# A change to a kernel

A Trainium2 kernel in raw Bass. Each change is traced through the code before it is run; then its result is given, and at the end why.

## The inputs

From the reference program:

~~~python
kernel_name = 'mk_prb_d1_jaxref_r8_0ee447'
~~~

The reference program's inputs, by name, type and shape:

~~~text
L0_attn_hidden_states: float32 [8, 256, 512]
L0_attn_Wq: float32 [4096, 512]
L0_attn_bq: float32 [4096]
L0_attn_Wk: float32 [1024, 512]
L0_attn_bk: float32 [1024]
L0_attn_Wv: float32 [1024, 512]
L0_attn_bv: float32 [1024]
L0_attn_Wo: float32 [512, 4096]
L0_attn_M: float32 [8, 128, 128]
L0_attn_z: float32 [8, 128]
L0_ffn_w: int8 [512, 512]
L0_ffn_w_scale: float32 [512, 512]
L0_ffn_b: float32 [512]
~~~

## The kernel

This version passes the check below. Parts that the changes do not touch are left out, as marked.

~~~python
from contextlib import ExitStack
import concourse.bass as bass
from concourse import mybir
F32 = mybir.dt.float32
F32R = mybir.dt.float32r
BF16 = mybir.dt.bfloat16
I8 = mybir.dt.int8
I32 = mybir.dt.int32
ALU = mybir.AluOpType
ACT = mybir.ActivationFunctionType
AX = mybir.AxisListType
LN_EPS = 1e-5
DEN_EPS = 1e-6
def retrieval_and_dense(nc, x_d, xT_d, WqT_d, bq_d, WoT_d, MT_d, z_d, w_d, wscale_d, b_d, out_d):
    P = 128
    T, _, HID = x_d.shape
    G, D = z_d.shape
    R, K, _, E = WqT_d.shape
# ... lines 19 to 28 stand in the diff
    with ExitStack() as ctx:
        def sb(name, shape, dt=F32):
            return ctx.enter_context(nc.sbuf_tensor(name, shape, dt))
        def bank(name):
            return ctx.enter_context(nc.psum_tensor(name, [P, 512], F32))
        def sem(name):
            return ctx.enter_context(nc.semaphore(name))
# ... lines 36 to 43 stand in the diff
        wd_lo = sb("wd_lo", [P, K, HID], F32R)
        P_hi = sb("P_hi", [P, G, HID], F32R)
        P_lo = sb("P_lo", [P, G, HID], F32R)
        Wo_sum = sb("Wo_sum", [P, 2, HID])
        MT = sb("MT", [P, G, D])
        bq_b = sb("bq_b", [P, E])
# ... lines 50 to 59 stand in the diff
        neg_half = sb("neg_half", [P, 1])
        stats = sb("stats", [P, 2, 6])
        meanvar = sb("meanvar", [P, T, 2])
        vareps = sb("vareps", [P, T])
        rstd = sb("rstd", [P, T])
        den = sb("den", [P, G])
        den_e = sb("den_e", [P, G])
        rden = sb("rden", [P, 2, G])
        warm_b = sb("warm_b", [P, HID], BF16)
# ... lines 69 to 93 stand in the diff
        warm_set = sem("warm_set")
        consts_set = sem("consts_set")
        stats_set = sem("stats_set")
        meanvar_ready = sem("meanvar_ready")
        vareps_ready = sem("vareps_ready")
        rstd_ready = sem("rstd_ready")
        mean_filled = sem("mean_filled")
        mean_copied = sem("mean_copied")
        xc_by_dve = sem("xc_by_dve")
        xc_by_pool = sem("xc_by_pool")
        xT_hi_ready = sem("xT_hi_ready")
        xT_lo_ready = sem("xT_lo_ready")
        wq_hi_ready = sem("wq_hi_ready")
        wq_lo_by_dve = sem("wq_lo_by_dve")
        wq_lo_by_pool = sem("wq_lo_by_pool")
        w_cast = sem("w_cast")
        wd_by_pool = sem("wd_by_pool")
        wd_by_dve = sem("wd_by_dve")
        wd_hi_ready = sem("wd_hi_ready")
        wd_lo_ready = sem("wd_lo_ready")
# ... lines 114 to 120 left out
        q_filled = sem("q_filled")
# ... lines 122 to 124 left out
        s_ready = sem("s_ready")
        sz_ready = sem("sz_ready")
        den_ready = sem("den_ready")
# ... lines 128 to 131 left out
        dense_filled = sem("dense_filled")
        dense_added = sem("dense_added")
# ... lines 134 to 143 left out
            else:
                eng.wait_ge(dve_pairs, DVE_HEADS.index(g) + 1)
        def wait_summed(eng, g):
            if g in POOL_HEADS:
                eng.wait_ge(pool_summed, POOL_HEADS.index(g) + 1)
            else:
# ... lines 150 to 167 stand in the diff
                        wait_pairs(sp, old)
                    else:
# ... lines 170 to 206 stand in the diff
                    wait_summed(sp, n // 2)
                load_x(t)
                load_xT(t)
                if t >= 10:
                    sp.wait_ge(attn_added, t - 9)
                    sp.dma_start(out_d[t - 10], x[:, t - 10, :]).then_inc(stored, 16)
            for t in range(T - 10, T - 1):
                sp.wait_ge(attn_added, t + 1)
                sp.dma_start(out_d[t], x[:, t, :]).then_inc(stored, 16)
            for c in range(2):
                cols = slice(c * HID // 2, (c + 1) * HID // 2)
                sp.wait_ge(attn_added, T + c)
                sp.dma_start(out_d[T - 1][:, cols], x[:, T - 1, cols]).then_inc(stored, 16)
            sp.wait_ge(stored, 16 * (T + 1))
        @block.gpsimd
        def _(pool):
            def rstd_of(t):
                pool.wait_ge(vareps_ready, t + 1)
                nc.gpsimd.tensor_tensor(rstd[:, t:t + 1], vareps[:, t:t + 1], neg_half[:], ALU.pow
                                        ).then_inc(rstd_ready, 1)
            def center(t):
                pool.wait_ge(mean_copied, t - 1)
                pool.wait_ge(xT_in[t], 16)
                nc.gpsimd.tensor_tensor(xT[:, t % XRING, :, :], xT[:, t % XRING, :, :],
# ... lines 231 to 243 stand in the diff
                first, second = stage(2 * g), stage(2 * g + 1)
                pool.wait_ge(stage_in[2 * g % SLOTS], 16 * (2 * g // SLOTS + 1))
                pool.wait_ge(stage_in[(2 * g + 1) % SLOTS], 16 * ((2 * g + 1) // SLOTS + 1))
                nc.gpsimd.tensor_tensor(first, first, second, ALU.add).then_inc(pool_pairs, 1)
                pool.wait_ge(pool_pairs, i + 1)
                if g >= 2:
                    pool.wait_ge(P_filled, g - 1)
                nc.gpsimd.tensor_tensor(Wo_sum[:, g % 2, :], first[:, :HID], first[:, HID:], ALU.add
                                        ).then_inc(pool_summed, 1)
# ... lines 253 to 260 stand in the diff
                    pool.wait_ge(b_in, 16)
                pool.wait_ge(dense_added, t + 1)
                nc.gpsimd.tensor_tensor(x[:, t, :], x[:, t, :], b_b[:], ALU.add).then_inc(b_added, 1)
            nc.gpsimd.memset(neg_half[:], -0.5).then_inc(consts_set, 1)
            nc.gpsimd.memset(ident[:], 0.0).then_inc(consts_set, 1)
# ... lines 266 to 310 stand in the diff
                act.wait_ge(mean_filled, t + 1)
                if t >= 4:
# ... lines 313 to 346 stand in the diff
            def copy_P_hi(g):
                act.wait_ge(P_filled, g + 1)
                nc.scalar.activation(P_hi[:, g, :], attn_ps[g % 2][:], ACT.Copy).then_inc(P_hi_ready, 1)
            def make_a(t):
                act.wait_ge(rden_ready, t + 1)
                act.wait_ge(sz_ready, 2 * t + 2)
                for g in range(G):
                    a_g = sbuf_s[:, t % SRING, g * D:(g + 1) * D]
                    last = nc.scalar.activation(a_g, a_g, ACT.Copy, scale=rden[:, t % 2, g:g + 1])
                last.then_inc(a_ready, 1)
            def copy_aT_hi(t):
                for h in range(2):
                    act.wait_ge(aT_filled, 2 * t + h + 1)
                    if t >= 2:
# ... lines 361 to 416 stand in the diff
        @block.vector
        def _(dve):
            def statistics(t):
                dve.wait_ge(x_in[t], 16)
                if t >= 2:
                    dve.wait_ge(meanvar_ready, t - 1)
                nc.vector.bn_stats(stats[:, t % 2, :], x[:, t, :]).then_inc(stats_set, 1)
            def mean_and_variance(t):
                dve.wait_ge(stats_set, t + 1)
                nc.vector.bn_aggr(meanvar[:, t, :], stats[:, t % 2, :]).then_inc(meanvar_ready, 1)
            def variance_eps(t):
                dve.wait_ge(meanvar_ready, t + 1)
                nc.vector.tensor_scalar_add(vareps[:, t:t + 1], meanvar[:, t, 1:2], LN_EPS).then_inc(vareps_ready, 1)
            def moments(t):
# ... lines 431 to 456 stand in the diff
                dve.wait_ge(wd_hi_ready, j + 1)
                nc.vector.tensor_tensor(wd_lo[:, ks, :], wd_raw[:, ks, :], wd_hi[:, ks, :].bitcast(F32), ALU.subtract
                                        ).then_inc(wd_lo_ready, 1)
            def sum_wo(g):
                i = DVE_HEADS.index(g)
                first, second = stage(2 * g), stage(2 * g + 1)
                dve.wait_ge(stage_in[2 * g % SLOTS], 16 * (2 * g // SLOTS + 1))
                dve.wait_ge(stage_in[(2 * g + 1) % SLOTS], 16 * ((2 * g + 1) // SLOTS + 1))
                nc.vector.tensor_tensor(first, first, second, ALU.add).then_inc(dve_pairs, 1)
                dve.wait_ge(dve_pairs, i + 1)
                if g >= 2:
                    dve.wait_ge(P_filled, g - 1)
                nc.vector.tensor_tensor(Wo_sum[:, g % 2, :], first[:, :HID], first[:, HID:], ALU.add
                                        ).then_inc(dve_summed, 1)
            def split_P_lo(g):
                dve.wait_ge(P_hi_ready, g + 1)
                nc.vector.tensor_tensor(P_lo[:, g, :], attn_ps[g % 2][:], P_hi[:, g, :].bitcast(F32), ALU.subtract
                                        ).then_inc(P_lo_ready, 1)
            def add_bias(t, h):
                if t == 0 and h == 0:
                    dve.wait_ge(bq_in, 16)
                if h == 0:
                    dve.wait_ge(rstd_ready, t + 1)
                    if t >= SRING:
                        dve.wait_ge(aT_filled, 2 * (t - SRING) + 2)
                dve.wait_ge(q_filled, 2 * t + h + 1)
                nc.vector.scalar_tensor_tensor(sbuf_s[:, t % SRING, halves(h)], q_bank(t, h)[:], rstd[:, t:t + 1],
                                               bq_b[:, halves(h)], ALU.mult, ALU.add).then_inc(q_biased, 1)
# ... lines 485 to 495 stand in the diff
                dve.wait_ge(den_e_ready, t + 1)
                if t >= 2:
                    dve.wait_ge(a_ready, t - 1)
# ... lines 499 to 505 stand in the diff
                    dve.wait_ge(aT_hi_ready, 2 * t + h + 1)
                    if t >= 2:
                        dve.wait_ge(attn_filled, t - 1)
                    gs = slice(h * GH, (h + 1) * GH)
                    nc.vector.tensor_tensor(aT_lo[:, t % 2, gs, :].rearrange("p g r -> p (g r)"), aT_ps[h][:],
                                            aT_hi[:, t % 2, gs, :].rearrange("p g r -> p (g r)").bitcast(F32),
                                            ALU.subtract).then_inc(aT_lo_ready, 1)
            def add_attn(t):
                dve.wait_ge(attn_filled, t + 1)
                dve.wait_ge(b_added, t + 1)
                nc.vector.tensor_tensor(x[:, t, :], attn_ps[t % 2][:], x[:, t, :], ALU.add).then_inc(attn_added, 1)
# ... lines 517 to 599 stand in the diff
                if t + 2 < T:
                    split_aT_lo(t + 2)
            for c in range(2):
                cols = slice(c * HID // 2, (c + 1) * HID // 2)
                dve.wait_ge(attn_filled, T + c)
                dve.wait_ge(b_added, T)
                nc.vector.tensor_tensor(x[:, T - 1, cols], last_attn_ps(c), x[:, T - 1, cols], ALU.add
                                        ).then_inc(attn_added, 1)
        @block.tensor
        def _(pe):
            def three_passes(out, x_hi, x_lo, w_hi, w_lo, start, stop):
                nc.tensor.matmul(out, x_hi, w_hi, start=start, stop=False)
                nc.tensor.matmul(out, x_hi, w_lo, start=False, stop=False)
                return nc.tensor.matmul(out, x_lo, w_hi, start=False, stop=stop)
# ... lines 614 to 639 stand in the diff
                if g == 0:
                    pe.wait_ge(M_in, 16)
                wait_summed(pe, g)
                if g < 2:
                    pe.wait_ge(q_biased, 3 + g)
                else:
                    pe.wait_ge(P_lo_ready, g - 1)
                nc.tensor.matmul(attn_ps[g % 2][:], MT[:, g, :], Wo_sum[:, g % 2, :], start=True, stop=True
                                 ).then_inc(P_filled, 1)
# ... lines 649 to 655 stand in the diff
                        last = nc.tensor.transpose(aT_ps[h][:, i * P:(i + 1) * P],
                                                   sbuf_s[:, t % SRING, g * D:(g + 1) * D], ident[:])
                    last.then_inc(aT_filled, 1)
            def product_attn(t):
                pe.wait_ge(P_lo_ready, G)
                if t >= 2:
                    pe.wait_ge(attn_added, t - 1)
                for g in range(G):
                    if g % GH == 0:
                        pe.wait_ge(aT_lo_ready, 2 * t + g // GH + 1)
                    last = three_passes(attn_ps[t % 2][:], aT_hi[:, t % 2, g, :], aT_lo[:, t % 2, g, :],
                                        P_hi[:, g, :], P_lo[:, g, :], g == 0, g == G - 1)
                last.then_inc(attn_filled, 1)
            pe.wait_ge(warm_set, 2)
            for i in range(3):
                nc.tensor.matmul(dense_ps[:], warm_r[:, 0:P], warm_r, start=True, stop=True)
            for i in range(4):
                nc.tensor.matmul(aT_ps[i % 2][:], warm_r[:, 0:P], warm_r, start=True, stop=True)
            for i in range(4):
# ... lines 675 to 728 stand in the diff
                product_attn(t)
                if t + 2 < T:
                    transpose_a(t + 2)
            for c in range(2):
                cols = slice(c * HID // 2, (c + 1) * HID // 2)
                for g in range(G):
                    if c == 0 and g % GH == 0:
                        pe.wait_ge(aT_lo_ready, 2 * (T - 1) + g // GH + 1)
                    if c == 0 and g == 0:
                        pe.wait_ge(attn_added, T - 2)
                    last = three_passes(last_attn_ps(c), aT_hi[:, (T - 1) % 2, g, :], aT_lo[:, (T - 1) % 2, g, :],
                                        P_hi[:, g, cols], P_lo[:, g, cols], g == 0, g == G - 1)
                last.then_inc(attn_filled, 1)
def kernel(**inputs):
# ... lines 743 to 747 left out
    laid_out = {
        "x": tiles,
        "xT": tiles.reshape(16, 128, 4, 128).transpose(0, 3, 2, 1).reshape(16, 128, 512),
# ... lines 751 to 770 left out
~~~

## The check

Each version is built for the chip and then run in the instruction-level simulator with its race detector on. The run must end, and the outputs must be finite and agree with the reference within bounds. A version can fail by a data race, a semaphore race, a deadlock, NaN or inf, wrong values, a read of memory that it has not written, or a refusal by the build. The simulator fills memory that was never written with NaN and refuses most reads of bytes that still belong to an earlier tile.

## Change 1, to the kernel above

~~~diff
--- before.py
+++ after.py
@@ -19,10 +19,12 @@
     HALF = E // 2
     GH = G // 2
     SLOTS = 6
+    OWN_SLOT = 3
     FIRST_ALIASED = T - 2 * (SLOTS - 1)
     LEAD = 5
-    SRING = 5
+    SRING = 6
     XRING = 4
+    HRING = 3
     POOL_HEADS = (0, 2, 4, 6)
     DVE_HEADS = (1, 3, 5, 7)
     assert P == D and HID == 512 and HALF == 512 and R == 4 and T == 16 and G == 8 and K == 4
@@ -36,8 +38,8 @@
         x = sb("x", [P, T, HID])
         stage_own = sb("stage_own", [P, 2 * HID])
         xT = sb("xT", [P, XRING, K, P])
-        xT_hi = sb("xT_hi", [P, 2, K, P], F32R)
-        xT_lo = sb("xT_lo", [P, 2, K, P], F32R)
+        xT_hi = sb("xT_hi", [P, HRING, K, P], F32R)
+        xT_lo = sb("xT_lo", [P, HRING, K, P], F32R)
         WqT_hi = sb("WqT_hi", [P, K, E], F32R)
         WqT_lo = sb("WqT_lo", [P, K, E], F32R)
         wd_hi = sb("wd_hi", [P, K, HID], F32R)
@@ -50,10 +52,9 @@
         z_b = sb("z_b", [P, E])
         b_b = sb("b_b", [P, HID])
         sbuf_s = sb("s", [P, SRING, E])
-        ebuf = sb("ebuf", [P, 2, E])
+        e_and_sz = sb("e_and_sz", [P, 2, E])
         aT_hi = sb("aT_hi", [P, 2, G, P], F32R)
         aT_lo = sb("aT_lo", [P, 2, G, P], F32R)
-        wd_raw = sb("wd_raw", [P, K, HID])
         w_words = sb("w_words", [P, K, HID // 4], I32)
         mean_b = sb("mean_b", [P, 2, P])
         ident = sb("ident", [P, P])
@@ -69,25 +70,35 @@
         warm_r = P_hi[:, 0, :]
         w_i8 = w_words[:].bitcast(I8)
         WqT_raw = sbuf_s[:, 0:K, :]
-        w_f32 = ebuf[:].rearrange("p r (a n) -> p (r a) n", n=HID)
+        ebuf = e_and_sz[:, 0, :]
+        szbuf = e_and_sz[:, 1, :]
+        w_f32 = e_and_sz[:].rearrange("p r (a n) -> p (r a) n", n=HID)
+        wd_raw = x[:, T - K:, :]
         def stage(n):
             s = n % SLOTS
-            if s == SLOTS - 1:
+            if s == OWN_SLOT:
                 return stage_own[:]
-            t = FIRST_ALIASED + 2 * s
+            t = FIRST_ALIASED + 2 * (s if s < OWN_SLOT else s - 1)
             return x[:, t:t + 2, :].rearrange("p t c -> p (t c)")
         q_ps = [bank("q0_ps"), bank("q1_ps")]
         dense_ps = bank("dense_ps")
         aT_ps = [bank("aT0_ps"), bank("aT1_ps")]
         attn_ps = [bank("attn0_ps"), bank("attn1_ps")]
         mean_ps = bank("mean_ps")
+        def last_piece_in(t):
+            i = (t - FIRST_ALIASED) // 2
+            s = i if i < OWN_SLOT else i + 1
+            return max(n for n in range(2 * G) if n % SLOTS == s)
+        def dense_bank(t):
+            return [dense_ps, aT_ps[0], aT_ps[1]][t] if t < 3 else dense_ps
         def q_bank(t, h):
             return attn_ps[h] if t == 1 else q_ps[h]
         def last_attn_ps(c):
             return [attn_ps[(T - 1) % 2], q_ps[0]][c][:, 0:HID // 2]
         x_in = [sem(f"x_in{t}") for t in range(T)]
         xT_in = [sem(f"xT_in{t}") for t in range(T)]
-        wq_in = [sem(f"wq_in{k}") for k in range(K)]
+        wq_first_in = [sem(f"wq_first_in{h}") for h in range(2)]
+        wq_in = [sem(f"wq_in{k}") for k in range(1, K)]
         stage_in = [sem(f"stage_in{s}") for s in range(SLOTS)]
         w_in, wscale_in, bq_in, z_in, b_in, M_in = (
             sem(n) for n in ("w_in", "wscale_in", "bq_in", "z_in", "b_in", "M_in"))
@@ -150,18 +161,24 @@
                 eng.wait_ge(dve_summed, DVE_HEADS.index(g) + 1)
         def halves(h):
             return slice(h * HALF, (h + 1) * HALF)
+        def chunks(j):
+            return slice(j * K // 2, (j + 1) * K // 2)
         @block.sync
         def _(sp):
             def load_x(t):
                 sp.dma_start(x[:, t, :], x_d[t]).then_inc(x_in[t], 16)
             def load_xT(t):
                 if t >= XRING:
-                    sp.wait_ge(xT_lo_ready, t - XRING + 1)
+                    sp.wait_ge(xT_lo_ready, t - XRING + 2)
                 sp.dma_start(xT[:, t % XRING, :, :].rearrange("p k r -> p (k r)"), xT_d[t]).then_inc(xT_in[t], 16)
+            def load_first_wq(h):
+                sp.dma_start(WqT_raw[:, 0, halves(h)], WqT_d[0, 0][:, halves(h)]).then_inc(wq_first_in[h], 16)
             def load_wq(k):
-                sp.dma_start(WqT_raw[:, k, :], WqT_d[0, k]).then_inc(wq_in[k], 16)
+                sp.dma_start(WqT_raw[:, k, :], WqT_d[0, k]).then_inc(wq_in[k - 1], 16)
             def load_wo(n):
                 g, j = n // 2, n % 2
+                if OWN_SLOT < n < SLOTS:
+                    sp.wait_ge(wd_lo_ready, 2)
                 if n >= SLOTS:
                     old = (n - SLOTS) // 2
                     if n % 2 == 1:
@@ -170,37 +187,37 @@
                         wait_summed(sp, old)
                 sp.dma_start(stage(n), WoT_d[g][:, j * 2 * HID:(j + 1) * 2 * HID]).then_inc(stage_in[n % SLOTS], 16)
             load_x(0)
+            load_first_wq(0)
             load_xT(0)
-            load_wq(0)
+            load_first_wq(1)
+            load_wq(1)
             load_x(1)
             load_xT(1)
-            for k in range(1, K):
-                load_wq(k)
+            load_wq(2)
+            load_x(2)
+            load_xT(2)
+            load_wq(3)
             sp.dma_start(w_words[:], w_d).then_inc(w_in, 16)
             sp.dma_start(wd_raw[:], wscale_d).then_inc(wscale_in, 16)
+            load_x(3)
+            load_xT(3)
             sp.dma_start(bq_b[:], bq_d.unsqueeze(0).to_broadcast([P, E])).then_inc(bq_in, 16)
-            load_x(2)
-            load_xT(2)
+            load_wo(0)
+            load_wo(1)
             sp.dma_start(MT[:], MT_d).then_inc(M_in, 16)
+            load_wo(2)
+            load_wo(3)
             sp.dma_start(z_b[:].rearrange("p (g d) -> p g d", g=G),
                          z_d.unsqueeze(0).to_broadcast([P, G, D])).then_inc(z_in, 16)
-            load_wo(0)
-            load_wo(1)
-            sp.dma_start(b_b[:], b_d.unsqueeze(0).to_broadcast([P, HID])).then_inc(b_in, 16)
-            load_x(3)
-            load_xT(3)
-            for n in range(2, 6):
-                load_wo(n)
             load_x(4)
             load_xT(4)
-            for n in range(6, 12):
-                load_wo(n)
+            sp.dma_start(b_b[:], b_d.unsqueeze(0).to_broadcast([P, HID])).then_inc(b_in, 16)
             load_x(5)
             load_xT(5)
-            for n in range(12, 16):
+            for n in range(4, 16):
                 load_wo(n)
             for t in range(6, T):
-                n = max(n for n in range(2 * G) if n % SLOTS == (t - FIRST_ALIASED) // 2)
+                n = last_piece_in(t)
                 if n % 2 == 1:
                     wait_pairs(sp, n // 2)
                 else:
@@ -231,13 +248,13 @@
                                         mean_b[:, t % 2, :].unsqueeze(1).to_broadcast([P, K, P]), ALU.subtract
                                         ).then_inc(xc_by_pool, 1)
             def split_wq_lo(k):
-                pool.wait_ge(wq_hi_ready, k + 2)
-                nc.gpsimd.tensor_tensor(WqT_lo[:, k, :], WqT_raw[:, k, :], WqT_hi[:, k, :].bitcast(F32), ALU.subtract
-                                        ).then_inc(wq_lo_by_pool, 1)
+                pool.wait_ge(wq_hi_ready, 2 * k + 2)
+                nc.gpsimd.tensor_tensor(WqT_lo[:, k, HALF:], WqT_raw[:, k, HALF:], WqT_hi[:, k, HALF:].bitcast(F32),
+                                        ALU.subtract).then_inc(wq_lo_by_pool, 1)
             def scale_w():
                 pool.wait_ge(wscale_in, 16)
-                pool.wait_ge(w_cast, 1)
-                nc.gpsimd.tensor_tensor(wd_raw[:, :K // 2, :], w_f32[:, :K // 2, :], wd_raw[:, :K // 2, :], ALU.mult
+                pool.wait_ge(w_cast, 2)
+                nc.gpsimd.tensor_tensor(wd_raw[:, K // 2:, :], w_f32[:, K // 2:, :], wd_raw[:, K // 2:, :], ALU.mult
                                         ).then_inc(wd_by_pool, 1)
             def sum_wo(g):
                 i = POOL_HEADS.index(g)
@@ -253,8 +270,12 @@
             def times_z(t, h):
                 if t == 0 and h == 0:
                     pool.wait_ge(z_in, 16)
+                if t == 0:
+                    pool.wait_ge(wd_by_pool, 1)
+                else:
+                    pool.wait_ge(den_ready, t)
                 pool.wait_ge(s_ready, 2 * t + h + 1)
-                nc.gpsimd.tensor_tensor(ebuf[:, t % 2, halves(h)], sbuf_s[:, t % SRING, halves(h)],
+                nc.gpsimd.tensor_tensor(szbuf[:, halves(h)], sbuf_s[:, t % SRING, halves(h)],
                                         z_b[:, halves(h)], ALU.mult).then_inc(sz_ready, 1)
             def add_b(t):
                 if t == 0:
@@ -266,45 +287,51 @@
             pool.wait_ge(consts_set, 2)
             nc.gpsimd.affine_select(out=ident[:], in_=ident[:], compare_op=ALU.not_equal, fill=1.0,
                                     base=0, pattern=[[-1, P]], channel_multiplier=1).then_inc(consts_set, 1)
+            rstd_of(0)
+            split_wq_lo(0)
             split_wq_lo(1)
-            rstd_of(0)
             rstd_of(1)
+            split_wq_lo(2)
+            rstd_of(2)
             split_wq_lo(3)
+            center(2)
             scale_w()
-            center(2)
-            rstd_of(2)
+            rstd_of(3)
             sum_wo(0)
+            center(3)
             times_z(0, 0)
+            rstd_of(4)
+            center(4)
             times_z(0, 1)
+            rstd_of(5)
             add_b(0)
-            center(3)
             sum_wo(2)
             times_z(1, 0)
             times_z(1, 1)
             add_b(1)
-            rstd_of(3)
-            center(4)
+            sum_wo(4)
+            add_b(2)
+            center(5)
             times_z(2, 0)
-            sum_wo(4)
+            sum_wo(6)
             times_z(2, 1)
-            add_b(2)
-            rstd_of(4)
-            sum_wo(6)
+            add_b(3)
+            add_b(4)
+            rstd_of(6)
             times_z(3, 0)
+            center(6)
             times_z(3, 1)
-            add_b(3)
-            rstd_of(5)
-            center(5)
-            times_z(4, 0)
-            times_z(4, 1)
-            add_b(4)
             for t in range(LEAD, T):
-                if t + 1 < T:
-                    rstd_of(t + 1)
-                    center(t + 1)
-                times_z(t, 0)
-                times_z(t, 1)
-                add_b(t)
+                times_z(t - 1, 0)
+                times_z(t - 1, 1)
+                if t + 2 < T:
+                    rstd_of(t + 2)
+                    center(t + 2)
+                if t > LEAD:
+                    add_b(t - 1)
+            times_z(T - 1, 0)
+            times_z(T - 1, 1)
+            add_b(T - 1)
         @block.scalar
         def _(act):
             def copy_mean(t):
@@ -313,34 +340,36 @@
                     act.wait_ge(xc_by_pool, t - 3)
                 nc.scalar.activation(mean_b[:, t % 2, :], mean_ps[:, 0:P], ACT.Copy
                                      ).then_inc(mean_copied, 1)
+            def copy_first_xT_hi(j):
+                act.wait_ge(xc_by_dve, j + 1)
+                nc.scalar.activation(xT_hi[:, 0, chunks(j), :], xT[:, 0, chunks(j), :], ACT.Copy
+                                     ).then_inc(xT_hi_ready, 1)
             def copy_xT_hi(t):
-                if t < 2:
-                    act.wait_ge(xc_by_dve, t + 1)
+                if t == 1:
+                    act.wait_ge(xc_by_dve, 3)
                 else:
                     act.wait_ge(xc_by_pool, t - 1)
-                    act.wait_ge(dense_filled, t - 1)
-                nc.scalar.activation(xT_hi[:, t % 2, :, :], xT[:, t % XRING, :, :], ACT.Copy
+                    if t >= HRING:
+                        act.wait_ge(dense_filled, t - HRING + 1)
+                nc.scalar.activation(xT_hi[:, t % HRING, :, :], xT[:, t % XRING, :, :], ACT.Copy
                                      ).then_inc(xT_hi_ready, 1)
-            def copy_wq_hi(k, cols):
-                act.wait_ge(wq_in[k], 16)
+            def copy_wq_hi(k, h):
+                cols = halves(h)
+                act.wait_ge(wq_first_in[h] if k == 0 else wq_in[k - 1], 16)
                 nc.scalar.activation(WqT_hi[:, k, cols], WqT_raw[:, k, cols], ACT.Copy).then_inc(wq_hi_ready, 1)
-            def cast_w():
+            def cast_w(j):
                 act.wait_ge(w_in, 16)
-                for j in range(2):
-                    ks = slice(j * K // 2, (j + 1) * K // 2)
-                    nc.scalar.activation(w_f32[:, ks, :], w_i8[:, ks, :], ACT.Copy).then_inc(w_cast, 1)
-            def copy_wd_hi():
-                for j in range(2):
-                    ks = slice(j * K // 2, (j + 1) * K // 2)
-                    act.wait_ge([wd_by_pool, wd_by_dve][j], 1)
-                    nc.scalar.activation(wd_hi[:, ks, :], wd_raw[:, ks, :], ACT.Copy).then_inc(wd_hi_ready, 1)
+                nc.scalar.activation(w_f32[:, chunks(j), :], w_i8[:, chunks(j), :], ACT.Copy).then_inc(w_cast, 1)
+            def copy_wd_hi(j):
+                act.wait_ge([wd_by_dve, wd_by_pool][j], 1)
+                nc.scalar.activation(wd_hi[:, chunks(j), :], wd_raw[:, chunks(j), :], ACT.Copy).then_inc(wd_hi_ready, 1)
             def exp_of(t, h):
                 act.wait_ge(q_biased, 2 * t + h + 1)
-                if t < 2:
-                    act.wait_ge([wd_by_pool, wd_by_dve][t], 1)
+                if t == 0:
+                    act.wait_ge(wd_by_dve, 1)
                 else:
-                    act.wait_ge(den_ready, t - 1)
-                e = ebuf[:, t % 2, halves(h)]
+                    act.wait_ge(s_ready, 2 * t - 1 + h)
+                e = ebuf[:, halves(h)]
                 nc.scalar.activation(e, sbuf_s[:, t % SRING, halves(h)], ACT.Relu, scale=-1.0).then_inc(qneg_ready, 1)
                 act.wait_ge(qneg_ready, 2 * t + h + 1)
                 nc.scalar.activation(e, e, ACT.Exp, scale=-1.0).then_inc(exp_ready, 1)
@@ -361,56 +390,62 @@
                         act.wait_ge(attn_filled, t - 1)
                     nc.scalar.activation(aT_hi[:, t % 2, h * GH:(h + 1) * GH, :].rearrange("p g r -> p (g r)"),
                                          aT_ps[h][:], ACT.Copy).then_inc(aT_hi_ready, 1)
-            copy_wq_hi(0, halves(0))
-            copy_xT_hi(0)
-            copy_wq_hi(0, halves(1))
+            copy_wq_hi(0, 0)
+            copy_wq_hi(0, 1)
+            copy_first_xT_hi(0)
+            copy_first_xT_hi(1)
+            copy_wq_hi(1, 0)
+            copy_wq_hi(1, 1)
+            copy_wq_hi(2, 0)
             copy_xT_hi(1)
-            for k in range(1, K):
-                copy_wq_hi(k, slice(0, E))
-            cast_w()
+            copy_wq_hi(2, 1)
+            copy_wq_hi(3, 0)
+            copy_wq_hi(3, 1)
             copy_mean(2)
-            copy_wd_hi()
+            cast_w(0)
+            cast_w(1)
+            copy_xT_hi(2)
+            copy_wd_hi(0)
+            copy_wd_hi(1)
             exp_of(0, 0)
             exp_of(0, 1)
+            copy_mean(3)
             exp_of(1, 0)
             exp_of(1, 1)
-            copy_xT_hi(2)
-            make_a(0)
-            copy_mean(3)
-            copy_P_hi(0)
+            copy_mean(4)
             copy_xT_hi(3)
             exp_of(2, 0)
+            copy_xT_hi(4)
+            exp_of(2, 1)
+            make_a(0)
+            copy_P_hi(0)
+            exp_of(3, 0)
             copy_P_hi(1)
+            exp_of(3, 1)
+            copy_mean(5)
+            copy_P_hi(2)
             make_a(1)
-            exp_of(2, 1)
-            copy_P_hi(2)
-            copy_mean(4)
-            exp_of(3, 0)
             copy_P_hi(3)
-            exp_of(3, 1)
-            make_a(2)
-            copy_xT_hi(4)
+            copy_xT_hi(5)
+            exp_of(4, 0)
             copy_P_hi(4)
-            exp_of(4, 0)
+            exp_of(4, 1)
             copy_P_hi(5)
-            copy_mean(5)
-            exp_of(4, 1)
-            make_a(3)
-            copy_xT_hi(5)
             copy_aT_hi(0)
             copy_P_hi(6)
             copy_P_hi(7)
-            copy_aT_hi(1)
+            copy_mean(6)
+            make_a(2)
             for t in range(LEAD, T):
-                if t > LEAD:
-                    copy_aT_hi(t - 4)
-                if t + 1 < T:
-                    copy_mean(t + 1)
-                exp_of(t, 0)
+                copy_aT_hi(t - 4)
                 if t + 1 < T:
                     copy_xT_hi(t + 1)
+                exp_of(t, 0)
                 exp_of(t, 1)
-                make_a(t - 1)
+                if t + 2 < T:
+                    copy_mean(t + 2)
+                make_a(t - 2)
+            make_a(T - 2)
             make_a(T - 1)
             for t in range(T - 4, T):
                 copy_aT_hi(t)
@@ -431,26 +466,36 @@
                 statistics(t)
                 mean_and_variance(t)
                 variance_eps(t)
-            def center(t):
-                dve.wait_ge(mean_filled, t + 1)
-                dve.wait_ge(xT_in[t], 16)
-                nc.vector.tensor_tensor(xT[:, t % XRING, :, :], xT[:, t % XRING, :, :],
+            def center_first(j):
+                dve.wait_ge(mean_filled, 1)
+                dve.wait_ge(xT_in[0], 16)
+                nc.vector.tensor_tensor(xT[:, 0, chunks(j), :], xT[:, 0, chunks(j), :],
+                                        mean_ps[:, 0:P].unsqueeze(1).to_broadcast([P, K // 2, P]),
+                                        ALU.subtract).then_inc(xc_by_dve, 1)
+            def center_second():
+                dve.wait_ge(mean_filled, 2)
+                dve.wait_ge(xT_in[1], 16)
+                nc.vector.tensor_tensor(xT[:, 1, :, :], xT[:, 1, :, :],
                                         mean_ps[:, 0:P].unsqueeze(1).to_broadcast([P, K, P]),
                                         ALU.subtract).then_inc(xc_by_dve, 1)
+            def split_first_xT_lo(j):
+                dve.wait_ge(xT_hi_ready, j + 1)
+                nc.vector.tensor_tensor(xT_lo[:, 0, chunks(j), :], xT[:, 0, chunks(j), :],
+                                        xT_hi[:, 0, chunks(j), :].bitcast(F32), ALU.subtract).then_inc(xT_lo_ready, 1)
             def split_xT_lo(t):
-                dve.wait_ge(xT_hi_ready, t + 1)
-                if t >= 2:
-                    dve.wait_ge(dense_filled, t - 1)
-                nc.vector.tensor_tensor(xT_lo[:, t % 2, :, :], xT[:, t % XRING, :, :],
-                                        xT_hi[:, t % 2, :, :].bitcast(F32), ALU.subtract).then_inc(xT_lo_ready, 1)
-            def split_wq_lo(k, cols, hi_by):
-                dve.wait_ge(wq_hi_ready, hi_by)
-                nc.vector.tensor_tensor(WqT_lo[:, k, cols], WqT_raw[:, k, cols], WqT_hi[:, k, cols].bitcast(F32),
+                dve.wait_ge(xT_hi_ready, t + 2)
+                if t >= HRING:
+                    dve.wait_ge(dense_filled, t - HRING + 1)
+                nc.vector.tensor_tensor(xT_lo[:, t % HRING, :, :], xT[:, t % XRING, :, :],
+                                        xT_hi[:, t % HRING, :, :].bitcast(F32), ALU.subtract).then_inc(xT_lo_ready, 1)
+            def split_wq_lo(k):
+                dve.wait_ge(wq_hi_ready, 2 * k + 1)
+                nc.vector.tensor_tensor(WqT_lo[:, k, :HALF], WqT_raw[:, k, :HALF], WqT_hi[:, k, :HALF].bitcast(F32),
                                         ALU.subtract).then_inc(wq_lo_by_dve, 1)
             def scale_w():
                 dve.wait_ge(wscale_in, 16)
-                dve.wait_ge(w_cast, 2)
-                nc.vector.tensor_tensor(wd_raw[:, K // 2:, :], w_f32[:, K // 2:, :], wd_raw[:, K // 2:, :], ALU.mult
+                dve.wait_ge(w_cast, 1)
+                nc.vector.tensor_tensor(wd_raw[:, :K // 2, :], w_f32[:, :K // 2, :], wd_raw[:, :K // 2, :], ALU.mult
                                         ).then_inc(wd_by_dve, 1)
             def split_wd_lo(j):
                 ks = slice(j * K // 2, (j + 1) * K // 2)
@@ -485,11 +530,11 @@
             def make_s(t, h):
                 s = sbuf_s[:, t % SRING, halves(h)]
                 dve.wait_ge(exp_ready, 2 * t + h + 1)
-                nc.vector.scalar_tensor_tensor(s, s, 0.0, ebuf[:, t % 2, halves(h)], ALU.max, ALU.add
+                nc.vector.scalar_tensor_tensor(s, s, 0.0, ebuf[:, halves(h)], ALU.max, ALU.add
                                                ).then_inc(s_ready, 1)
             def denominator(t):
                 dve.wait_ge(sz_ready, 2 * t + 2)
-                nc.vector.reduce_sum(den[:], ebuf[:, t % 2, :].rearrange("p (g d) -> p g d", g=G), AX.X
+                nc.vector.reduce_sum(den[:], szbuf.rearrange("p (g d) -> p g d", g=G), AX.X
                                      ).then_inc(den_ready, 1)
                 dve.wait_ge(den_ready, t + 1)
                 nc.vector.tensor_scalar_add(den_e[:], den[:], DEN_EPS).then_inc(den_e_ready, 1)
@@ -499,7 +544,7 @@
                 nc.vector.reciprocal(rden[:, t % 2, :], den_e[:]).then_inc(rden_ready, 1)
             def add_dense(t):
                 dve.wait_ge(dense_filled, t + 1)
-                nc.vector.scalar_tensor_tensor(x[:, t, :], dense_ps[:], rstd[:, t:t + 1], x[:, t, :],
+                nc.vector.scalar_tensor_tensor(x[:, t, :], dense_bank(t)[:], rstd[:, t:t + 1], x[:, t, :],
                                                ALU.mult, ALU.add).then_inc(dense_added, 1)
             def split_aT_lo(t):
                 for h in range(2):
@@ -517,83 +562,86 @@
             nc.vector.memset(warm_r.bitcast(F32), 0.0).then_inc(warm_set, 1)
             nc.vector.memset(warm_b[:], 0.0).then_inc(warm_set, 1)
             moments(0)
-            center(0)
-            split_wq_lo(0, halves(0), 1)
-            split_xT_lo(0)
-            split_wq_lo(0, halves(1), 2)
+            split_wq_lo(0)
+            center_first(0)
+            center_first(1)
+            split_first_xT_lo(0)
+            split_first_xT_lo(1)
             moments(1)
-            center(1)
+            split_wq_lo(1)
+            center_second()
+            split_wq_lo(2)
             split_xT_lo(1)
-            split_wq_lo(2, slice(0, E), 4)
             moments(2)
+            split_wq_lo(3)
             scale_w()
+            split_xT_lo(2)
+            moments(3)
+            add_bias(0, 0)
+            add_bias(0, 1)
             split_wd_lo(0)
             split_wd_lo(1)
-            add_bias(0, 0)
-            add_bias(0, 1)
             add_bias(1, 0)
+            add_bias(1, 1)
+            add_bias(2, 0)
             make_s(0, 0)
-            add_bias(1, 1)
             make_s(0, 1)
-            split_xT_lo(2)
+            moments(4)
+            add_bias(2, 1)
+            sum_wo(1)
             add_dense(0)
-            moments(3)
+            split_xT_lo(3)
+            moments(5)
+            make_s(1, 0)
+            add_dense(1)
+            make_s(1, 1)
+            split_xT_lo(4)
+            make_s(2, 0)
+            add_dense(2)
             denominator(0)
-            make_s(1, 0)
-            make_s(1, 1)
-            sum_wo(1)
-            add_dense(1)
+            sum_wo(3)
+            add_bias(3, 0)
+            make_s(2, 1)
             split_P_lo(0)
+            make_s(3, 0)
+            add_bias(3, 1)
+            split_P_lo(1)
+            make_s(3, 1)
             denominator(1)
-            split_xT_lo(3)
-            add_bias(2, 0)
-            split_P_lo(1)
-            add_bias(2, 1)
-            sum_wo(3)
-            moments(4)
-            make_s(2, 0)
+            add_dense(3)
+            sum_wo(5)
             split_P_lo(2)
-            make_s(2, 1)
-            add_dense(2)
-            add_bias(3, 0)
+            add_bias(4, 0)
+            split_xT_lo(5)
             split_P_lo(3)
+            add_bias(4, 1)
+            sum_wo(7)
+            make_s(4, 0)
+            split_P_lo(4)
+            make_s(4, 1)
+            add_dense(4)
+            split_P_lo(5)
+            split_aT_lo(0)
             denominator(2)
-            add_bias(3, 1)
-            make_s(3, 0)
-            sum_wo(5)
-            make_s(3, 1)
-            split_xT_lo(4)
-            moments(5)
-            add_dense(3)
-            split_P_lo(4)
-            denominator(3)
-            add_bias(4, 0)
-            sum_wo(7)
-            split_P_lo(5)
-            add_bias(4, 1)
-            make_s(4, 0)
-            make_s(4, 1)
-            split_xT_lo(5)
-            add_dense(4)
-            split_aT_lo(0)
             split_P_lo(6)
             split_P_lo(7)
-            split_aT_lo(1)
-            denominator(4)
+            moments(6)
             for t in range(LEAD, T):
-                if t > LEAD:
-                    split_aT_lo(t - 4)
+                split_aT_lo(t - 4)
+                if t + 1 < T:
+                    split_xT_lo(t + 1)
                 add_bias(t, 0)
-                if t + 1 < T:
-                    moments(t + 1)
+                if t == LEAD:
+                    denominator(t - 2)
+                if t + 2 < T:
+                    moments(t + 2)
                 add_bias(t, 1)
                 make_s(t, 0)
                 make_s(t, 1)
-                if t + 1 < T:
-                    split_xT_lo(t + 1)
+                denominator(t - 1)
                 add_dense(t)
-                denominator(t)
                 add_attn(t - LEAD)
+            denominator(T - 1)
             split_aT_lo(T - 4)
             for t in range(T - LEAD, T - 1):
                 add_attn(t)
@@ -614,26 +662,44 @@
             def spread_mean(t):
                 pe.wait_ge(meanvar_ready, t + 1)
                 if 1 <= t <= 2:
-                    pe.wait_ge(xc_by_dve, t)
+                    pe.wait_ge(xc_by_dve, t + 1)
                 elif t >= 3:
                     pe.wait_ge(mean_copied, t - 2)
                 nc.tensor.transpose(mean_ps[:, 0:P], meanvar[:, t, 0:1].to_broadcast([P, P]), ident[:]).then_inc(mean_filled, 1)
             def q_chunk(t, h, k):
-                return three_passes(q_bank(t, h)[:], xT_hi[:, t % 2, k, :], xT_lo[:, t % 2, k, :],
+                return three_passes(q_bank(t, h)[:], xT_hi[:, t % HRING, k, :], xT_lo[:, t % HRING, k, :],
                                     WqT_hi[:, k, halves(h)], WqT_lo[:, k, halves(h)], k == 0, k == K - 1)
+            def hi_hi(t, h, k):
+                if t == 1 and k == 0:
+                    pe.wait_ge(xT_hi_ready, 3)
+                elif t == 0:
+                    pe.wait_ge(xT_hi_ready, 1 + k // 2)
+                    pe.wait_ge(wq_hi_ready, 2 * k + h + 1)
+                nc.tensor.matmul(q_bank(t, h)[:], xT_hi[:, t, k, :], WqT_hi[:, k, halves(h)], start=k == 0, stop=False)
+            def lo_hi(t, h, k):
+                if t == 1 and k == 0:
+                    pe.wait_ge(xT_lo_ready, 3)
+                elif t == 0:
+                    pe.wait_ge(xT_lo_ready, 1 + k // 2)
+                nc.tensor.matmul(q_bank(t, h)[:], xT_lo[:, t, k, :], WqT_hi[:, k, halves(h)], start=False, stop=False)
+            def hi_lo(t, h, k):
+                if t == 0:
+                    pe.wait_ge([wq_lo_by_dve, wq_lo_by_pool][h], k + 1)
+                return nc.tensor.matmul(q_bank(t, h)[:], xT_hi[:, t, k, :], WqT_lo[:, k, halves(h)], start=False,
+                                        stop=k == K - 1)
             def product_q(t, h):
-                pe.wait_ge(xT_lo_ready, t + 1)
+                pe.wait_ge(xT_lo_ready, t + 2)
                 pe.wait_ge(q_biased, h + 1 if t == 2 else 2 * t - 1 + h)
                 for k in range(K):
                     last = q_chunk(t, h, k)
                 last.then_inc(q_filled, 1)
             def product_dense(t):
-                if t >= 1:
-                    pe.wait_ge(dense_added, t)
+                if t >= 3:
+                    pe.wait_ge(dense_added, 1 if t == 3 else t)
                 for k in range(K):
                     if t == 0:
                         pe.wait_ge(wd_lo_ready, 2 * k // K + 1)
-                    last = three_passes(dense_ps[:], xT_hi[:, t % 2, k, :], xT_lo[:, t % 2, k, :],
+                    last = three_passes(dense_bank(t)[:], xT_hi[:, t % HRING, k, :], xT_lo[:, t % HRING, k, :],
                                         wd_hi[:, k, :], wd_lo[:, k, :], k == 0, k == K - 1)
                 last.then_inc(dense_filled, 1)
             def product_P(g):
@@ -649,7 +715,9 @@
             def transpose_a(t):
                 pe.wait_ge(a_ready, t + 1)
                 for h in range(2):
-                    if t >= 1:
+                    if t == 0:
+                        pe.wait_ge(dense_added, 2 + h)
+                    else:
                         pe.wait_ge(aT_lo_ready, 2 * t - 1 + h)
                     for i in range(GH):
                         g = h * GH + i
@@ -675,54 +743,73 @@
                 nc.tensor.matmul(dense_ps[:], warm_b[:, 0:P], warm_b[:], start=True, stop=True)
             pe.wait_ge(consts_set, 3)
             spread_mean(0)
-            for k in range(K):
-                for t in range(2):
-                    if k == 0 and t == 1:
-                        spread_mean(1)
-                    if k == 0:
-                        pe.wait_ge(xT_lo_ready, t + 1)
-                    for h in range(2):
-                        if t == 0:
-                            if k == 0:
-                                pe.wait_ge(wq_lo_by_dve, h + 1)
-                            elif k == 2:
-                                pe.wait_ge(wq_lo_by_dve, 3)
-                            else:
-                                pe.wait_ge(wq_lo_by_pool, (k + 1) // 2)
-                        last = q_chunk(t, h, k)
-                        if k == K - 1:
-                            last.then_inc(q_filled, 1)
+            for i in range(5):
+                nc.tensor.matmul(dense_ps[:], warm_b[:, 0:P], warm_b[:], start=True, stop=True)
+            hi_hi(0, 0, 0)
+            hi_lo(0, 0, 0)
+            hi_hi(0, 1, 0)
+            lo_hi(0, 0, 0)
+            lo_hi(0, 1, 0)
+            hi_lo(0, 1, 0)
+            hi_hi(0, 0, 1)
+            hi_hi(0, 1, 1)
+            lo_hi(0, 0, 1)
+            lo_hi(0, 1, 1)
+            spread_mean(1)
+            hi_lo(0, 0, 1)
+            hi_lo(0, 1, 1)
+            hi_hi(0, 0, 2)
+            lo_hi(0, 0, 2)
+            for k in range(2):
+                for h in range(2):
+                    hi_hi(1, h, k)
+                    hi_lo(1, h, k)
+                    lo_hi(1, h, k)
             spread_mean(2)
+            hi_lo(0, 0, 2)
+            hi_hi(0, 1, 2)
+            lo_hi(0, 1, 2)
+            hi_lo(0, 1, 2)
+            for h in range(2):
+                hi_hi(1, h, 2)
+                lo_hi(1, h, 2)
+                hi_lo(1, h, 2)
+            for t in range(2):
+                for h in range(2):
+                    hi_hi(t, h, 3)
+                    lo_hi(t, h, 3)
+                    hi_lo(t, h, 3).then_inc(q_filled, 1)
+            product_q(2, 0)
+            spread_mean(3)
+            product_q(2, 1)
             product_dense(0)
+            spread_mean(4)
             product_dense(1)
-            spread_mean(3)
-            product_q(2, 0)
+            product_dense(2)
+            product_q(3, 0)
             product_P(0)
-            product_q(2, 1)
+            product_q(3, 1)
             product_P(1)
-            product_dense(2)
+            product_dense(3)
+            spread_mean(5)
             product_P(2)
-            spread_mean(4)
-            product_q(3, 0)
+            product_q(4, 0)
             product_P(3)
-            product_q(3, 1)
-            product_dense(3)
+            product_q(4, 1)
             product_P(4)
-            spread_mean(5)
-            product_q(4, 0)
+            product_dense(4)
             product_P(5)
-            product_q(4, 1)
             transpose_a(0)
-            product_dense(4)
             product_P(6)
             product_P(7)
             transpose_a(1)
+            spread_mean(6)
             for t in range(LEAD, T):
                 product_q(t, 0)
-                if t + 1 < T:
-                    spread_mean(t + 1)
                 product_q(t, 1)
                 product_dense(t)
+                if t + 2 < T:
+                    spread_mean(t + 2)
                 product_attn(t - LEAD)
                 transpose_a(t - 3)
             for t in range(T - LEAD, T - 1):
~~~

### Trace

1. The hunks in order.
   - Constants: OWN_SLOT=3, SRING 5→6, HRING=3.
   - xT_hi and xT_lo get 3 slots.
   - ebuf [P,2,E] becomes e_and_sz, split into a one-slot ebuf and szbuf. wd_raw becomes x[:,12:16].
   - stage() is remapped. last_piece_in, dense_bank and wq_first_in are added.
   - SP: the load order changes, a wd_lo_ready wait is added, and load_xT waits one count higher.
   - Pool: half-width split_wq_lo, scale_w on the upper chunk, den_ready waits, new order.
   - ACT: xT_hi(0) in two chunks, wq_hi in halves, new waits in exp_of, new order.
   - DVE: center_first, center_second, halved splits, szbuf in denominator, dense_bank, new order.
   - PE: hi_hi, lo_hi and hi_lo, dense banks, transpose_a(0) waits, new order.

2. Space. wd_raw frees 4·512·4 = 8192 B. sbuf_s adds 4096 B, and xT_hi and xT_lo add 2048 B each. The net change is 0. One semaphore is added. Of the new APs, ebuf is [P,1024], and w_f32 keeps its shape, [P,4,512].

3. stage() and x. FIRST_ALIASED = 6. Slots 0, 1, 2 are x6-7, x8-9, x10-11. Slot 3 is own, slot 4 is x12-13, slot 5 is x14-15. Does a Wo piece overwrite wd_raw early? Pieces 4 and 5 wait `wd_lo_ready, 2`. That follows both split_wd_lo, each behind copy_wd_hi, which is behind the scaling. Closed. last_piece_in gives n=12, 13, 14, 10, 11 for the pairs from t=6. Even pieces wait summed and odd ones wait pairs, matching the last reader of first and of second.

4. e_and_sz. w_f32 chunks 0-1 are exactly ebuf and chunks 2-3 exactly szbuf. exp_of(0) waits wd_by_dve, and DVE now scales `:K // 2`. times_z(0) waits wd_by_pool, and Pool scales the upper half. For later t, exp_of(t,h) waits s_ready 2t-1+h, which is make_s(t-1,h), the only reader of that half. times_z(t) waits den_ready t, which is the reduce of t-1. Both single buffers are protected.

5. WqT_raw occupies sbuf_s slots 0-3. May add_bias(0,0) overwrite slot 0 while Pool still reads it? Before the first q_filled, PE passed hi_lo(0,1,2), which needs wq_lo_by_pool 3, and hi_lo(0,0,3), which needs wq_lo_by_dve 4. Slot 0 is free. Slot 1 onward needs q_filled 3, after pool count 4. Slots 4 and 5 are new memory, and t=6 waits aT_filled 2.

6. Weight counts. ACT's order is (0,0),(0,1),(1,0),(1,1),(2,0),(2,1),(3,0),(3,1), giving 1 to 8. DVE waits 2k+1, Pool 2k+2, PE 2k+h+1. All match. wq_in[k-1] has three entries for k=1..3.

7. xT counts. xT_hi_ready and xT_lo_ready are 1 and 2 for t=0, then t+2. load_xT(t) waits t-XRING+2, exactly tile t-4. copy_xT_hi(3) waits dense_filled 1 and copy_xT_hi(15) waits 13, tiles 0 and 12 of the same slot. PE matmuls complete in program order (the Trainium skill on TensorE), so the q reads are covered too.

8. PE products. Each (t,h,k) for t=0,1 gets hi_hi, lo_hi and hi_lo once. Each group starts with hi_hi(k=0) as start and ends with hi_lo(k=3) as stop. Groups open together lie in four different banks, so no start clears another's bits (the Trainium skill, PSUM). hi_lo for t=1 always follows the t=0 wait for the same k and h. q_filled rises in order (0,0),(0,1),(1,0),(1,1).

9. mean_ps. center_first gives xc_by_dve 1 and 2, and spread_mean(1) waits 2. center_second gives 3, and spread_mean(2) waits 3. From t=3, mean_copied t-2 is copy_mean(t-1). Closed.

10. Dense banks. Tiles 0, 1, 2 use dense_ps, aT_ps[0], aT_ps[1]. Tile 3 waits dense_added 1, since tile 0 held dense_ps. Tile 4 waits 4. transpose_a(0) waits dense_added 2 and 3 for its halves, the reads of tiles 1 and 2. The five extra warm matmuls write dense_ps before any dense product.

11. Deadlock in the opening?
    - DVE center_second needs spread_mean(1). PE reaches it after wq_hi_ready 4, xT_lo_ready 1 and pool count 1. ACT gives wq 3, 4, 5 before it blocks in copy_xT_hi(1), so split_wq_lo(1) passes and center_second completes.
    - copy_xT_hi(2) needs center(2). Pool reaches that after split_wq_lo(3), wq_hi_ready 8, already done on ACT. mean_copied 1 precedes it on ACT.
    - split_xT_lo(2), add_bias(0,*) and split_wd_lo then pass. SP has already issued loads through tile 5, since its earlier waits are only xT_lo_ready 2 and 3.

12. Middle of the opening.
    - spread_mean(4) needs moments(4), after make_s(0,1), and copy_mean(3), after exp_of(0,1). Both are reachable.
    - center(4) needs copy_mean(4), which needs xc_by_pool 1. exp_of(2,0) needs make_s(1,0), whose exp_ready 3 precedes copy_mean(4).
    - split_xT_lo(4) waits for ACT past exp_of(2,0), whose q_biased 5 and s_ready 3 are earlier on DVE.
    - sum_wo(3) needs P_filled 2. PE gives P(0) and P(1) after q_biased 6, already issued. split_P_lo(0) needs make_a(0), after denominator(0), which is earlier on DVE.

13. Wo chain. sum_wo(5) needs P_filled 4: P(3) needs P_lo_ready 2, ahead of it on DVE. sum_wo(7) needs P_filled 6: P(5) needs split_P_lo(3), and dense(4) needs add_dense(3), both earlier. P(7) needs P_lo_ready 6, and split_P_lo(5) does not wait on P(6). Pool sum_wo(6) needs P_filled 5 and sits after times_z(2,0), which needs den_ready 2, already given. moments(6) needs load_x(6), which needs pool_summed for head 6. Reachable.

14. Loop, t=5. Pool times_z(4,0) needs den_ready 4, given by the special denominator(3) after add_bias(5,0). That needs sz_ready 8, issued before the loop. center(6) sits between times_z(3,0) and (3,1), and its copy_mean(6) precedes the ACT loop. denominator(4) then needs times_z(4,1) and a_ready 3, make_a(2). All met.

15. Loop, t=10. DVE split_aT_lo(6) needs transpose_a(6), the end of PE trip 9, and make_a(6), ACT trip 8. split_xT_lo(11) needs center(11), Pool trip 9. moments(12) needs load_x(12); SP has only passed attn_added 2 for out tile 1. spread_mean(12) follows dense(10), and copy_mean(12) waits xc_by_pool 9, center(10). add_attn(5) needs add_b(5), Pool trip 6.

16. Last trips. At t=15, make_a(13), then (14) and (15), match denominator(14) in the loop and denominator(15) after it, which waits a_ready 14. transpose_a reaches 12 in the loop and 13-15 in the tail. copy_aT_hi and split_aT_lo reach 11 and then 12-15. add_b covers 0-15 once.

17. Every changed count and shared byte range closes, and no wait cycle appears. The riskiest new access is the DMA of Wo pieces 4 and 5 over wd_raw, closed by `sp.wait_ge(wd_lo_ready, 2)`. Next is the single szbuf, closed by `pool.wait_ge(den_ready, t)`. The forecast is a pass, with residual risk in the long hand-made orders.

Verdict before the run: it passes the check (chance of passing: 92 in 100).

### Result

The version passed the check.

## Why change 1 passed

A near version failed with a semaphore race:

~~~text
SemaphoreRace: Activation (I-429) waits for semaphore $132 wq_in0 >= 16, which can be met by SP (I-53) (incremented it to 16) and also by SP (I-55) (incremented it to 32): on hardware the wait may pass after either.
~~~

From that version to this one:

~~~diff
--- before.py
+++ after.py
@@ -98,5 +98,6 @@
         x_in = [sem(f"x_in{t}") for t in range(T)]
         xT_in = [sem(f"xT_in{t}") for t in range(T)]
-        wq_in = [sem(f"wq_in{k}") for k in range(K)]
+        wq_first_in = [sem(f"wq_first_in{h}") for h in range(2)]
+        wq_in = [sem(f"wq_in{k}") for k in range(1, K)]
         stage_in = [sem(f"stage_in{s}") for s in range(SLOTS)]
         w_in, wscale_in, bq_in, z_in, b_in, M_in = (
@@ -171,6 +172,8 @@
                     sp.wait_ge(xT_lo_ready, t - XRING + 2)
                 sp.dma_start(xT[:, t % XRING, :, :].rearrange("p k r -> p (k r)"), xT_d[t]).then_inc(xT_in[t], 16)
-            def load_wq(k, cols):
-                sp.dma_start(WqT_raw[:, k, cols], WqT_d[0, k][:, cols]).then_inc(wq_in[k], 16)
+            def load_first_wq(h):
+                sp.dma_start(WqT_raw[:, 0, halves(h)], WqT_d[0, 0][:, halves(h)]).then_inc(wq_first_in[h], 16)
+            def load_wq(k):
+                sp.dma_start(WqT_raw[:, k, :], WqT_d[0, k]).then_inc(wq_in[k - 1], 16)
             def load_wo(n):
                 g, j = n // 2, n % 2
@@ -185,14 +188,14 @@
                 sp.dma_start(stage(n), WoT_d[g][:, j * 2 * HID:(j + 1) * 2 * HID]).then_inc(stage_in[n % SLOTS], 16)
             load_x(0)
-            load_wq(0, halves(0))
+            load_first_wq(0)
             load_xT(0)
-            load_wq(0, halves(1))
-            load_wq(1, slice(0, E))
+            load_first_wq(1)
+            load_wq(1)
             load_x(1)
             load_xT(1)
-            load_wq(2, slice(0, E))
+            load_wq(2)
             load_x(2)
             load_xT(2)
-            load_wq(3, slice(0, E))
+            load_wq(3)
             sp.dma_start(w_words[:], w_d).then_inc(w_in, 16)
             sp.dma_start(wd_raw[:], wscale_d).then_inc(wscale_in, 16)
@@ -353,5 +356,5 @@
             def copy_wq_hi(k, h):
                 cols = halves(h)
-                act.wait_ge(wq_in[k], 16 * (h + 1) if k == 0 else 16)
+                act.wait_ge(wq_first_in[h] if k == 0 else wq_in[k - 1], 16)
                 nc.scalar.activation(WqT_hi[:, k, cols], WqT_raw[:, k, cols], ACT.Copy).then_inc(wq_hi_ready, 1)
             def cast_w(j):
~~~

The place most easily broken is the split load of weight chunk 0. SP now brings it in two DMAs, `load_first_wq(0)` and `load_first_wq(1)`, with `load_xT(0)` between them and no wait before the second. ACT wants the first half early.

The near version gave both DMAs `wq_in[k]` and waited `16 * (h + 1) if k == 0 else 16`. Its message names the wait `wq_in0 >= 16`, met by I-53 (to 16) and by I-55 (to 32). Those two are the half loads, since in the near version only `load_wq(0, halves(0))` and `load_wq(0, halves(1))` increment `wq_in[0]`. The rule is the message's: a wait that two unordered increments can meet. The Trainium skill's DMA page gives the cause: engines finish independently, so increments of two DMAs in flight on one semaphore can add up to 16 before the first has landed. Harm on a chip is not run.

Here `then_inc(wq_first_in[h], 16)` gives each half its own semaphore, and ACT waits `wq_first_in[h] if k == 0 else wq_in[k - 1]` at 16. Chunks 1 to 3 keep one DMA and one semaphore each, at indices 0 to 2 of `wq_in`. Four semaphores became five.

The aliased buffers hold too: `sp.wait_ge(wd_lo_ready, 2)` guards `wd_raw` against pieces 4 and 5, and `pool.wait_ge(den_ready, t)` guards `szbuf`.

The trace in hindsight. The forecast was right. Steps 3 to 5 and 7 to 16 carry it by closing the aliases, counts and wait order. Step 6 touches the place where the near version failed, but says only that `wq_in[k-1]` "has three entries"; it never asks whether the two unordered DMAs of chunk 0 share a semaphore, so that risk stayed unclosed.

Step 4 is false in "the only reader of that half": the in-place `nc.scalar.activation(e, e, ACT.Exp, scale=-1.0)` reads it as well. That read is ordered before `make_s` by `exp_ready`, so the conclusion stands. Step 5 is false in "Slots 4 and 5 are new memory": `SRING` was 5, so slot 4 existed and only slot 5 is new. Neither belongs to `WqT_raw`, which is `sbuf_s[:, 0:K, :]`, so that conclusion stands too.

The pass settles, for the simulator, the residual doubt of step 17 about the hand-made orders.

To carry over. When one load is split into two DMAs so that a consumer can start on the first part, check that each unordered DMA has its own semaphore; a threshold of 16 on a shared one does not tell which DMA landed.
